# A change to a kernel

A Trainium2 kernel in Tile for eight cores. Each change is traced through the code before it is run; then its result is given, and at the end why.

## The inputs

From the reference program:

~~~python
kernel_name = 'mk_rec_standalone_d1_rec_40f637'
_drawn_inputs = setup_float32
def setup_float32(seed: int = 0):
    np.random.seed(seed)
    _w = jnp.asarray
    def _rec_inputs():
        import jax
        import jax.numpy as jnp
        _rk = jax.random.key(0)
        r_x = 7.22013e-05 + 1.00017 * jax.random.normal(jax.random.fold_in(_rk, 1), (4096, 512), jnp.float32)
        return r_x
    r_x = _rec_inputs()
    def _L0_rec_setup():
        import jax, jax.numpy as jnp
        import numpy as np
        IN, H1, H2, H3, H4, OUT = (512, 2048, 2048, 1024, 512, 1)
        key = jax.random.key(0)
        ks = jax.random.split(key, 12)
        def lin(k, fan_in, fan_out):
            bound = 1.0 / np.sqrt(fan_in)
            k1, k2 = jax.random.split(k)
            W = jax.random.uniform(k1, (fan_out, fan_in), jnp.float32, -bound, bound)
            b = jax.random.uniform(k2, (fan_out,), jnp.float32, -bound, bound)
            return (W, b)
        x = jax.random.normal(ks[0], (16384, IN), jnp.float32)
        cross_w = jnp.ones((IN,), jnp.float32)
        cross_b = jnp.zeros((IN,), jnp.float32)
        W1, b1 = lin(ks[1], IN, H1)
        W2, b2 = lin(ks[2], H1, H2)
        W3, b3 = lin(ks[3], H2, H3)
        W4, b4 = lin(ks[4], H3, H4)
        Wo, bo = lin(ks[5], H4, OUT)
        return {'x': x, 'cross_w': cross_w, 'cross_b': cross_b, 'W1': W1, 'b1': b1, 'W2': W2, 'b2': b2, 'W3': W3, 'b3': b3, 'W4': W4, 'b4': b4, 'Wo': Wo, 'bo': bo}
    _L0_rec_all = _L0_rec_setup()
    _L0_rec_in = {k: v for k, v in _L0_rec_all.items() if k in ('cross_w', 'cross_b', 'W1', 'b1', 'W2', 'b2', 'W3', 'b3', 'W4', 'b4', 'Wo', 'bo', )}
    del _L0_rec_all
    return {
        "r_x": r_x,
        "L0_rec_cross_w": _L0_rec_in["cross_w"],
        "L0_rec_cross_b": _L0_rec_in["cross_b"],
        "L0_rec_W1": _L0_rec_in["W1"],
        "L0_rec_b1": _L0_rec_in["b1"],
        "L0_rec_W2": _L0_rec_in["W2"],
        "L0_rec_b2": _L0_rec_in["b2"],
        "L0_rec_W3": _L0_rec_in["W3"],
        "L0_rec_b3": _L0_rec_in["b3"],
        "L0_rec_W4": _L0_rec_in["W4"],
        "L0_rec_b4": _L0_rec_in["b4"],
        "L0_rec_Wo": _L0_rec_in["Wo"],
        "L0_rec_bo": _L0_rec_in["bo"],
    }
def setup_float32(seed=0):
    import zlib
    import numpy as np
    out = dict(_drawn_inputs(seed))
    spreads = {'L0_rec_cross_w': (1.0, 0.2), 'L0_rec_cross_b': (0.0, 0.8)}
    factors = {'L0_rec_b1': 27.041, 'L0_rec_b2': 8.0, 'L0_rec_b3': 8.0, 'L0_rec_b4': 4.327}
    for name, (base, spread) in spreads.items():
        noise = np.random.default_rng([zlib.crc32(name.encode()), seed]).standard_normal(out[name].shape)
        drawn = base * np.exp(spread * noise) if base else spread * noise
        out[name] = jnp.asarray(drawn.astype(out[name].dtype))
    for name, factor in factors.items():
        out[name] = (out[name] * factor).astype(out[name].dtype)
    return out
def setup_inputs():
    return {k: jnp.asarray(v).astype(jnp.bfloat16) for k, v in setup_float32(0).items()}
~~~

## The kernel

This version passes the check below.

~~~python
from concourse import mybir
BF = mybir.dt.bfloat16
F32 = mybir.dt.float32
ACT = mybir.ActivationFunctionType
ALU = mybir.AluOpType
ET = mybir.EngineType
P = 128
T = 512
H = 256
def input_shard_spec():
    return {"r_x": (("core_a", "core_b", "hbm"), None)}
def kernel(tc, ins, outs):
    nc = tc.nc
    out = outs[0]
    x = ins["r_x"]
    W1, W2, W3, W4 = [ins["L0_rec_W%d" % i] for i in (1, 2, 3, 4)]
    with (
        tc.sbuf_pool(name="const", bufs=1) as cp,
        tc.sbuf_pool(name="raw", bufs=6) as rp,
        tc.sbuf_pool(name="sums", bufs=2) as sp,
        tc.sbuf_pool(name="first", bufs=4) as gp,
        tc.sbuf_pool(name="left", bufs=1) as lp,
        tc.sbuf_pool(name="right", bufs=2) as ip,
        tc.sbuf_pool(name="small", bufs=1) as qp,
        tc.sbuf_pool(name="tmp", bufs=2) as tp,
        tc.sbuf_pool(name="scl", bufs=4) as hp,
        tc.psum_pool(name="ps", bufs=8) as pp,
        tc.manual_schedule(),
    ):
        def bank(dtype=F32, n=T, p=P):
            return pp.tile([p, n], dtype, name="ps", tag="ps")
        def four(t, o, n):
            return t[:, o : o + 4 * n].rearrange("p (k n) -> p k n", k=4)
        xh = ip.tile([P, 8 * T], BF, name="right12", tag="right12")
        xT = [four(xh, s * 4 * H, H) for s in (0, 1)]
        w1 = []
        wlow = rp.tile([P, 8 * T], BF, name="wlow", tag="raw")
        whigh = rp.tile([P, 8 * T], BF, name="whigh", tag="raw")
        def load_w1(r, n):
            t = four(whigh, 4 * (r - 1024), n) if n == T else four(wlow, 4 * r, n)
            nc.sync.dma_start_transpose(out=t, in_=W1[r : r + n, :])
            for m in range(n // P):
                w1.append(t[:, :, m * P : (m + 1) * P])
        nc.sync.dma_start_transpose(out=xT[0][:], in_=x[0:H, :])
        load_w1(0, 256)
        nc.sync.dma_start_transpose(out=xT[1][:], in_=x[H:T, :])
        load_w1(256, 256)
        load_w1(512, 256)
        load_w1(768, 256)
        load_w1(1024, 512)
        load_w1(1536, 512)
        raws = []
        for Wl, pairs in ((W2, 8), (W3, 4)):
            for i in range(pairs):
                t = rp.tile([P, 16, 2 * P], BF, name="raw", tag="raw")
                nc.sync.dma_start_transpose(out=t[:], in_=Wl[i * 256 : (i + 1) * 256, :])
                raws.append(t)
        w4 = rp.tile([P, 8, T], BF, name="w4", tag="raw")
        nc.sync.dma_start_transpose(out=w4[:], in_=W4[:, :])
        crow = cp.tile([8, P], BF, name="crow")
        nc.gpsimd.dma_start(out=crow[0:4, :], in_=ins["L0_rec_cross_w"][:].rearrange("(k p) -> k p", p=P))
        nc.gpsimd.dma_start(out=crow[4:8, :], in_=ins["L0_rec_cross_b"][:].rearrange("(k p) -> k p", p=P))
        ident = cp.tile([64, 64], BF, name="ident")
        nc.gpsimd.memset(ident[:], 1.0)
        nc.gpsimd.affine_select(
            out=ident[:], in_=ident[:], compare_op=ALU.is_equal, fill=0.0, base=0,
            pattern=[[-1, 64]], channel_multiplier=1,
        )
        prow = cp.tile([64, P], BF, name="prow")
        off = {}
        r = 0
        for n in ("b1", "b2", "b3", "b4", "Wo"):
            v = ins["L0_rec_" + n]
            src = v[:, :].flatten() if n == "Wo" else v[:]
            k = src.shape[0] // P
            nc.gpsimd.dma_start(out=prow[r : r + k, :], in_=src.rearrange("(k p) -> k p", p=P))
            off[n] = r
            r += k
        npar = r
        bo = cp.tile([1, 1], BF, name="bo")
        nc.gpsimd.dma_start(out=bo[:], in_=ins["L0_rec_bo"][:].unsqueeze(1))
        z = cp.tile([P, T], BF, name="z")
        nc.vector.memset(z[:], 0.0)
        warm = bank()
        for _ in range(6):
            nc.tensor.matmul(warm[:], lhsT=z[:, 0:P], rhs=z[:], start=True, stop=True)
        zf = cp.tile([P, 1], F32, name="zf")
        nc.scalar.activation(zf[:], z[:, 0:1], ACT.Relu)
        cps = bank(BF, 8)
        nc.tensor.transpose(cps[:], crow[:], ident[0:8, 0:8])
        cwb = cp.tile([P, 8], BF, name="cwb")
        nc.vector.tensor_copy(cwb[:], cps[:])
        cbb = cwb[:, 4:8]
        nc.tensor.matmul(warm[:, 0:H], lhsT=z[:, 0:P], rhs=z[:, 0:H], start=True, stop=True)
        cbf = cp.tile([P, 4], F32, name="cbf")
        nc.vector.tensor_copy(cbf[:], cps[:, 4:8])
        xl = ip.tile([P, 8 * T // 2], F32, name="right12", tag="right12")
        xw1 = xl[:, 0:T].rearrange("p (s t) -> p s t", s=2)
        l1t = xl[:, T : 3 * T]
        h0 = [four(xh, (2 + s) * 4 * H, H) for s in (0, 1)]
        def cross(s):
            xw = bank()
            for k in range(4):
                nc.tensor.matmul(xw[:, 0:H], lhsT=cwb[:, k : k + 1].to_broadcast([P, P]), rhs=xT[s][:, k, :], start=k == 0, stop=k == 3)
            return xw
        def widen(s, xw):
            nc.scalar.activation(xw1[:, s, :], xw[:, 0:H], ACT.Identity, bias=1.0)
        def scale(s, ks):
            for k in ks:
                t = hp.tile([P, H], F32, name="h0t", tag="h0t")
                nc.vector.tensor_tensor(out=t[:], in0=xw1[:, s, :], in1=xT[s][:, k, :], op=ALU.mult)
                if k:
                    nc.scalar.activation(h0[s][:, k, :], t[:], ACT.Identity, bias=cbf[:, k : k + 1])
                else:
                    nc.gpsimd.tensor_scalar(
                        out=h0[s][:, k, :], in0=t[:], scalar1=cbf[:, k : k + 1], scalar2=None, op0=ALU.add
                    )
        par = cp.tile([P, 64], F32, name="par")
        parb = cp.tile([P, 64], BF, name="parb")
        def params():
            pt = bank(BF, 64)
            nc.tensor.transpose(pt[:, :npar], prow[:npar, :], ident[:npar, :npar])
            nc.vector.tensor_copy(par[:, :npar], pt[:, :npar])
            return pt
        c1 = cp.tile([P, 2], F32, name="c1")
        def l1(j, s, rhs):
            ps = bank()
            for m in (0, 1):
                for k in range(4):
                    nc.tensor.matmul(
                        ps[:, m * H : (m + 1) * H], lhsT=w1[2 * j + m][:, k, :], rhs=rhs[s][:, k, :],
                        start=m == k == 0, stop=k == 3, skip_group_check=True,
                    )
            return ps
        def l1_bias():
            ps = bank(n=2)
            for m in (0, 1):
                for k in range(4):
                    nc.tensor.matmul(
                        ps[:, m : m + 1], lhsT=w1[m][:, k, :], rhs=cbb[:, k : k + 1], start=k == 0, stop=k == 3,
                        skip_group_check=True,
                    )
            return ps
        def l1_unscaled(ps, s):
            t = l1t[:, s * T : (s + 1) * T].rearrange("p (m t) -> p m t", m=2)
            nc.vector.tensor_tensor(
                out=t, in0=ps[:].rearrange("p (m t) -> p m t", m=2),
                in1=xw1[:, s : s + 1, :].to_broadcast([P, 2, H]), op=ALU.mult,
            )
            return t
        def half(h, m, c):
            return h[:, m // 2, 2 * c + m % 2, :]
        def l1_evac(src, j, s, bias):
            for m in (0, 1):
                nc.scalar.activation(
                    half(h1, 2 * j + m, s), src[:, m * H : (m + 1) * H], ACT.Relu,
                    bias=bias[:, m : m + 1],
                )
        def l1_b(j):
            b = off["b1"] + 2 * j
            return par[:, b : b + 2]
        FORMS = (
            (0, 0, 1, 1, ALU.add), (1, 0, 0, 0, ALU.subtract), (0, 0, 0, 1, ALU.add), (1, 0, 1, 1, ALU.add),
            (0, 1, 1, 1, ALU.subtract),
        )
        class Right:
            def __init__(self, h, d):
                self.h, self.d = h, d
                self.in12 = None
                self.one = {}
            def t13(self, j):
                nc.vector.tensor_tensor(
                    out=self.d[:, j, 0:2, :], in0=self.h[:, j, 2:4, :], in1=self.h[:, j, 0:3:2, :], op=ALU.subtract
                )
            def t2(self, j):
                nc.vector.tensor_tensor(
                    out=self.d[:, j, 2, :], in0=self.h[:, j, 3, :], in1=self.d[:, j, 0, :], op=ALU.subtract
                )
            def t4(self, j):
                nc.vector.tensor_tensor(
                    out=self.d[:, j, 3, :], in0=self.h[:, j, 1, :], in1=self.d[:, j, 2, :], op=ALU.subtract
                )
            def tops(self, j):
                return [(512, lambda: self.t13(j)), (256, lambda: self.t2(j)), (256, lambda: self.t4(j))]
            def tsum(self, j):
                for n, fn in self.tops(j):
                    fn()
            def ops12(self, k0, k1, lo, hi, eng):
                if self.in12 is None:
                    self.in12 = ip.tile([P, 8 * T], BF, name="right12", tag="right12")[:].rearrange(
                        "p (x k n t) -> p x k n t", x=2, k=4, n=4
                    )
                if k1 > k0 + 1:
                    o = self.in12[:, lo, k0:k1]
                    h = self.h[:, 2 * k0 : 2 * k1, lo, :].rearrange("p (k r) (c t) -> p k r c t", r=2, c=2)
                else:
                    o = self.in12[:, lo:hi, k0]
                    h = self.h[:, 2 * k0 : 2 * k1, lo:hi, :].rearrange("p r x (c t) -> p x r c t", c=2)
                return self.four(o, h, eng)
            def ops(self, x, k0, k1, eng):
                if x not in self.one:
                    n = "right%d" % x
                    self.one[x] = (ip if x == 5 else lp).tile([P, 4 * T], BF, name=n, tag=n)[:].rearrange("p (k n t) -> p k n t", k=4, n=4)
                d = (self.h if x == 3 else self.d)[:, 2 * k0 : 2 * k1, {5: 0, 4: 3, 3: 3}[x], :].rearrange("p (k r) (c t) -> p k r c t", r=2, c=2)
                return self.four(self.one[x][:, k0:k1], d, eng)
            def inner12(self, *a):
                for n, fn in self.ops12(*a):
                    fn()
            def four(self, o, b, eng):
                n = o.shape[1] * P
                sub = lambda o, x, y: lambda: eng.tensor_tensor(out=o, in0=x, in1=y, op=ALU.subtract)
                return [
                    (2 * n, sub(o[:, :, 0:2, :], b[:, :, :, 1, :], b[:, :, 0, :, :])),
                    (n, sub(o[:, :, 2, :], b[:, :, 1, 1, :], o[:, :, 0, :])),
                    (n, sub(o[:, :, 3, :], b[:, :, 1, 0, :], o[:, :, 2, :])),
                ]
        h1 = cp.tile([P, 8, 4, H], BF, name="h1")
        da, db = [cp.tile([P, 8, 4, H], BF, name=n) for n in ("da", "db")]
        R1 = Right(h1, da)
        class WSums:
            def __init__(self, t):
                self.t, self.n = t, t.shape[1] // 2
                self.s = {}
                self.a = [[t[:, c::2, r * P : (r + 1) * P] for c in (0, 1)] for r in (0, 1)]
            def sum(self, n, eng):
                pool = gp if n == 1 else sp
                self.s[n] = pool.tile([P, 8, P], BF, name="s%d" % n, tag="s%d" % n)
                a, s = self.a, self.get
                i0, i1, op = {
                    1: lambda: (a[1][0], a[1][1], ALU.add), 2: lambda: (s(1), a[0][0], ALU.subtract),
                    3: lambda: (a[0][0], a[1][0], ALU.subtract), 4: lambda: (a[0][1], s(2), ALU.subtract),
                }[n]()
                eng.tensor_tensor(out=s(n), in0=i0, in1=i1, op=op)
            def get(self, n):
                return self.s[n][:, : self.n, :]
        class Left:
            def __init__(self, wa, wb, kind, tag=None, place=None):
                self.w, self.kind = (wa, wb), kind
                self.x = x = 2 if kind == 12 else 1
                tag = tag or "left%d" % kind
                if place is None:
                    place = (ip if tag == "left5" else lp).tile([P, 4 * x * T], BF, name=tag, tag=tag)[:]
                self.s = place.rearrange(
                    "p (n k x m) -> p n k x m", n=4, k=4, x=x
                )
            def a(self, i, r):
                w = self.w[i]
                if self.kind in (3, 5):
                    return w.get({3: 4, 5: 1}[self.kind])[:, r::2, :].unsqueeze(2)
                m, lo = {4: (P, 1), 2: (0, 1)}.get(self.kind, (0, 0))
                t = w.t[:, :, m : m + P].rearrange("p (k r x) m -> p r k x m", r=2, x=2)
                return t[:, r, :, lo : lo + self.x, :]
            def sum(self, n, eng):
                s, a = self.s, self.a
                i0, i1, op = {
                    1: lambda: (a(1, 0), a(1, 1), ALU.add), 2: lambda: (s[:, 0], a(0, 0), ALU.subtract),
                    3: lambda: (a(0, 0), a(1, 0), ALU.subtract), 4: lambda: (a(0, 1), s[:, 1], ALU.subtract),
                }[n]()
                eng.tensor_tensor(out=s[:, n - 1], in0=i0, in1=i1, op=op)
        COL, STEP, HOP = 0.000512, 0.068, 0.1
        def cost(n):
            return STEP + n * 0.00052
        class Flow:
            def __init__(self, ve):
                self.pe, self.ve, self.ae = 0.0, ve, 0.0
                self.jobs, self.outs, self.n, self.free, self.spare, self.direct = [], [], 0, True, 0.2, False
            def job(self, key, n, fn, at=0.0, prio=0):
                self.chain(key, [(n, fn)], at, prio)
            def chain(self, key, ops, at=0.0, prio=0, n=None, after=()):
                if n is None:
                    self.n += 1
                    n = self.n
                self.jobs.append((prio, n, key, cost(ops[0][0]), at, ops, after))
                self.jobs.sort(key=lambda j: j[:2])
            def run(self, j):
                self.jobs.remove(j)
                prio, n, key, c, at, ops, after = j
                self.need(*after)
                ops[0][1]()
                self.ve = max(self.ve, at) + c
                if ops[1:]:
                    self.chain(key, ops[1:], self.ve + 0.13, prio, n)
            def need(self, *keys):
                while True:
                    todo = [j for j in self.jobs if j[2] in keys]
                    if not todo:
                        return
                    self.run(min(todo, key=lambda j: (j[4] > self.ve, j[0], j[1])))
            def fill(self, upto):
                while self.jobs:
                    ready = [j for j in self.jobs if j[4] <= self.ve and not any(i[2] in j[6] for i in self.jobs)]
                    if not ready:
                        at = min(j[4] for j in self.jobs if j[4] > self.ve)
                        if at >= upto:
                            return
                        self.ve = at
                        continue
                    if self.ve + ready[0][3] > upto + 0.05 * len(self.jobs) - 0.15:
                        return
                    self.run(ready[0])
            def vec(self, r, n, out, in0, in1, op=ALU.add):
                if not self.direct:
                    self.fill(r)
                nc.vector.tensor_tensor(out=out, in0=in0, in1=in1, op=op)
                self.ve = max(self.ve, r) + cost(n)
            def copy(self, o, i, r=None):
                r = max(r or 0.0, self.pe) + HOP
                if self.free:
                    self.flush(r)
                nc.scalar.copy(o, i)
                n = i.shape[-1]
                self.ae = max(self.ae, r) + 0.05 + n * 0.00083
                return self.ae + HOP
            def out(self, r, fn, then, late):
                self.outs.append((r, fn, then, late))
                self.outs.sort(key=lambda o: o[0])
            def emit(self, o):
                self.outs.remove(o)
                t, fn, then, late = o
                fn()
                self.ae = max(self.ae, t) + 0.37
                then(self.ae + HOP)
            def flush(self, r):
                while self.outs and max(self.ae, self.outs[0][0]) + 0.37 <= r - self.spare:
                    self.emit(self.outs[0])
            def flush_ready(self):
                while self.outs and self.outs[0][0] <= self.pe:
                    self.emit(self.outs[0])
            def flush_late(self):
                for o in [o for o in self.outs if o[3]]:
                    self.emit(o)
            def flush_all(self, late=True):
                for o in [o for o in self.outs if late or not o[3]]:
                    self.emit(o)
        F = Flow(0.0)
        def f32t(name):
            return tp.tile([P, H], F32, name=name, tag=name)
        def small(name):
            return qp.tile([P, P], F32, name=name, tag=name)
        def matmuls(ps, lhs, rhs, ks, n, start):
            for k in ks:
                nc.tensor.matmul(
                    ps, lhsT=lhs(k), rhs=rhs(k), start=start and k == 0, stop=k == n - 1, skip_group_check=True
                )
                F.pe += rhs(k).shape[-1] * COL
        def inner(x, X, L, R, i):
            al, ar, bl, br = [X[p][:, q * P : (q + 1) * P] for p in "ab" for q in (0, 1)]
            lone = x in (2, 3, 4)
            S = lambda n: lambda k: L.s[:, n - 1, k, i, :]
            A = lambda p, r: lambda k: L.a(p, r)[:, k, i, :]
            src = R.d[:, :, 0, :] if x == 5 else R.d[:, :, 3, :] if x == 4 else R.h[:, :, 3 if x == 3 else x - 1, :]
            B = lambda r, c: lambda k: src[:, 2 * k + r, c * P : (c + 1) * P]
            D = lambda n: lambda k: (R.one[x] if x > 2 else R.in12[:, x - 1])[:, k, {1: 0, 3: 1, 2: 2, 4: 3}[n], :]
            if x == 3:
                pu, t = f32t("c7"), f32t("c7")
                f, u2 = t[:, 0:P], t[:, P:H]
            else:
                f, u2 = [small("%s%d" % (n, x)) for n in ("f", "w")]
                pu = qp.tile([P, H if lone else P], F32, name="u%d" % x, tag="u%d" % x)
            mul = lambda ps, lhs, rhs, start=False: matmuls(ps, lhs, rhs, range(4), 4, start)
            u1 = pu[:, P:H] if lone else pu[:]
            mul(bl, A(0, 0), B(0, 0), lone)
            F.copy(pu[:, 0:P] if lone else al, bl)
            yield
            mul(ar, S(1), D(1))
            F.copy(f[:], ar)
            yield
            mul(bl, S(2), D(2))
            F.copy(u1, bl)
            yield
            mul(al, A(0, 1), B(1, 0))
            yield
            if not lone:
                mul(ar, S(4), B(1, 1))
                F.vec(F.pe + HOP, P, ar, u1, ar)
                yield
            mul(bl, S(3), D(3))
            t = F.copy(u2[:], bl)
            yield
            if lone:
                mul(ar, S(4), B(1, 1))
                yield
            mul(bl, A(1, 1), D(4))
            if lone:
                F.vec(F.pe + HOP, H, X["a"], pu[:], X["a"])
            F.vec(max(t, F.pe + HOP), P, br, u2[:], f[:])
            yield
        class Pair:
            def __init__(self, key, ws, R, hn, i, b0, X):
                self.key, self.ws, self.R, self.hn, self.i, self.X = key, ws, R, hn, i, X
                self.lo, self.hi = 2 * i, 2 * i + 1
                self.bl, self.bh = [par[:, b0 + m : b0 + m + 1] for m in (self.lo, self.hi)]
                self.t = {}
                self.at = {}
                self.start2 = True
                self.place = {}
            def mul(self, m, ps, start, ks=None):
                ws, h, d, t = self.ws, self.R.h, self.R.d, self.ws.t
                s = {3: 4, 5: 1, 6: 2, 7: 3}.get(m)
                F.need((self.key, s))
                lhs = {
                    1: lambda k: t[:, 2 * k, 0:P], 2: lambda k: t[:, 2 * k + 1, 0:P],
                    4: lambda k: t[:, 2 * k + 1, P : 2 * P],
                }.get(m, lambda k: ws.get(s)[:, k, :])
                rhs = {
                    1: lambda k: h[:, k, 0, :], 2: lambda k: h[:, k, 1, :], 3: lambda k: h[:, k, 3, :],
                    4: lambda k: d[:, k, 3, :], 5: lambda k: d[:, k, 0, :], 6: lambda k: d[:, k, 2, :],
                    7: lambda k: d[:, k, 1, :],
                }[m]
                matmuls(ps, lhs, rhs, ks or range(ws.n), ws.n, start)
            def out(self, r, c, src, t):
                def fn():
                    nc.scalar.activation(
                        self.place.get((r, c), half(self.hn, self.hi if r else self.lo, c)), src, ACT.Relu,
                        bias=self.bh if r else self.bl,
                    )
                F.out(t, fn, lambda t: self.done(r, c, t), (r, c) == (1, 0))
            def done(self, r, c, t):
                pass
            def hold(self, n):
                self.t[n] = f32t("c%d" % n)
                self.at[n] = F.copy(self.t[n][:], self.X[1 if n > 5 else n], None)
            def add(self, r, c, n, src, t):
                y = hp.tile([P, H], F32, name="y", tag="h0t")
                F.vec(max(t, self.at[n]), H, y[:], self.t[n][:], src)
                self.out(r, c, y[:], F.ve + HOP + 0.3)
            def add12(self):
                y = hp.tile([P, H], F32, name="y", tag="h0t")
                F.vec(self.at[6], H, y[:], self.t[6][:], self.X[5])
                F.vec(F.pe + HOP, H, y[:], y[:], self.X[3])
                self.out(0, 1, y[:], F.ve + HOP + 0.3)
            def step(self, m, part=None):
                n = self.ws.n
                ks = {None: range(n), 0: range(n // 2), 1: range(n // 2, n)}[part]
                X = self.X[{1: 1, 5: 5, 2: 2, 6: 1, 3: 5, 7: 1, 4: 1}[m]]
                self.mul(m, X, m in (1, 5) or m == 2 and self.start2, ks)
                if part == 0:
                    return
                if m in (6, 7):
                    self.hold(m)
                if m == 3:
                    self.add(0, 1, 6, X, F.pe + HOP)
                if m == 7:
                    self.add(1, 1, 7, self.t[5][:], 0.0)
                if m == 4:
                    self.out(1, 0, X, F.pe + HOP)
        x0w = cross(0)
        widen(0, x0w)
        p00 = l1(0, 0, xT)
        x1w = cross(1)
        p01 = l1(0, 1, xT)
        scale(0, (0, 1))
        widen(1, x1w)
        scale(0, (2, 3))
        scale(1, (0,))
        pt = params()
        scale(1, (1, 2, 3))
        pb1 = l1_bias()
        b = off["b1"]
        nc.vector.tensor_tensor(out=c1[:], in0=pb1[:], in1=par[:, b : b + 2], op=ALU.add)
        nc.vector.tensor_copy(parb[:, :npar], pt[:, :npar])
        h2 = cp.tile([P, 8, 4, H], BF, name="h2")
        scratch = h2[:].rearrange("p j n t -> p (j n) t")
        rsum = scratch[:, 0:10, :].rearrange("p (a k) t -> p a k t", k=2)
        def l1_rsums():
            for o, s0, k0, s1, k1, op in ((0, 0, 0, 1, 1, ALU.add), (1, 0, 1, 0, 0, ALU.subtract), (2, 1, 0, 1, 1, ALU.subtract)):
                nc.vector.tensor_tensor(out=rsum[:, o], in0=h0[s0][:, k0::2, :], in1=h0[s1][:, k1::2, :], op=op)
            nc.vector.tensor_tensor(
                out=scratch[:, 6:10, :], in0=h0[0][:], in1=h0[1][:], op=ALU.add
            )
        class Seven:
            def __init__(self, J, row, eng):
                self.J = J
                self.lsum = lsum = scratch[:, row : row + 5, :].rearrange("p n (k m) -> p n k m", k=2)
                self.la = la = [[w1[2 * J + r][:, c::2, :] for c in (0, 1)] for r in (0, 1)]
                for n in (3, 2, 0, 4, 1):
                    f = FORMS[n]
                    eng.tensor_tensor(out=lsum[:, n], in0=la[f[0]][f[1]], in1=la[f[2]][f[3]], op=f[4])
            def mul(self, n, ps, start):
                lsum, la = self.lsum, self.la
                lhs, rhs = {
                    1: (lsum[:, 0], rsum[:, 0]), 2: (lsum[:, 3], h0[0][:, 0::2, :]), 3: (la[0][0], rsum[:, 2]),
                    4: (la[1][1], rsum[:, 1]), 5: (lsum[:, 2], h0[1][:, 1::2, :]),
                    6: (lsum[:, 1], [rsum[:, 3, 0, :], rsum[:, 4, 0, :]]), 7: (lsum[:, 4], [rsum[:, 3, 1, :], rsum[:, 4, 1, :]]),
                }[n]
                for k in (0, 1):
                    nc.tensor.matmul(
                        ps[:, 0:H], lhsT=lhs[:, k, :], rhs=rhs[k] if n > 5 else rhs[:, k, :],
                        start=start and k == 0, stop=k == 1, skip_group_check=True,
                    )
            def out(self, r, c, src):
                m = 2 * self.J + r
                b = off["b1"] + m
                nc.scalar.activation(half(h1, m, c), src, ACT.Relu, bias=par[:, b : b + 1])
            def begin(self):
                self.pb, self.pa, self.pc = bank(), bank(), bank()
                self.mul(2, self.pb, True)
                self.mul(5, self.pa, True)
                self.mul(1, self.pc, True)
                self.v = hp.tile([P, H], F32, name="lv", tag="h0t")[:]
                nc.scalar.copy(self.v, self.pb[:, 0:H])
            def sum1(self):
                nc.vector.tensor_tensor(out=self.v, in0=self.v, in1=self.pa[:, 0:H], op=ALU.add)
            def sum2(self):
                nc.vector.tensor_tensor(out=self.v, in0=self.pc[:, 0:H], in1=self.v, op=ALU.subtract)
            def middle(self):
                self.mul(4, self.pb, False)
                self.mul(3, self.pa, False)
            def middle_out(self):
                self.out(1, 0, self.pb[:, 0:H])
                self.out(0, 1, self.pa[:, 0:H])
            def end(self):
                self.mul(7, self.pb, False)
                self.mul(6, self.pa, False)
            def end_sums(self):
                self.u = [hp.tile([P, H], F32, name="lu", tag="h0t") for r in (0, 1)]
                for u, ps in zip(self.u, (self.pb, self.pa)):
                    nc.vector.tensor_tensor(out=u[:], in0=self.v, in1=ps[:, 0:H], op=ALU.add)
            def end_out(self):
                for r in (0, 1):
                    self.out(r, r, self.u[r][:])
        def tsums(*js):
            for fn in (R1.t13, R1.t2, R1.t4):
                for j in js:
                    fn(j)
        s3 = Seven(3, 10, nc.gpsimd)
        r0 = l1_unscaled(p00, 0)
        r1 = l1_unscaled(p01, 1)
        l1_evac(l1(1, 0, h0), 1, 0, l1_b(1))
        l1_evac(r0.rearrange("p m t -> p (m t)"), 0, 0, c1)
        l1_evac(l1(2, 0, h0), 2, 0, l1_b(2))
        l1_evac(r1.rearrange("p m t -> p (m t)"), 0, 1, c1)
        l1_rsums()
        s5 = Seven(5, 15, nc.vector)
        e1, e2 = l1(1, 1, h0), l1(2, 1, h0)
        s3.begin()
        s3.sum1()
        s3.sum2()
        l1_evac(e1, 1, 1, l1_b(1))
        l1_evac(e2, 2, 1, l1_b(2))
        e = l1(4, 0, h0)
        s3.middle()
        s3.middle_out()
        tsums(0, 1)
        s5.begin()
        l1_evac(e, 4, 0, l1_b(4))
        s5.sum1()
        R1.t13(2)
        s5.sum2()
        R1.t2(2)
        R1.t4(2)
        l1_evac(l1(4, 1, h0), 4, 1, l1_b(4))
        s3.end()
        s3.end_sums()
        s5.middle()
        s5.middle_out()
        s3.end_out()
        R1.tsum(4)
        R1.t13(3)
        l1_evac(l1(6, 0, h0), 6, 0, l1_b(6))
        s5.end()
        s5.end_sums()
        s5.end_out()
        R1.t2(3)
        R1.t4(3)
        W = [WSums(r) for r in raws] + [WSums(w4[:, :, 0 : 2 * P])]
        first, second = Left(W[0], W[1], 1, "left5"), Left(W[0], W[1], 2, "right4")
        R1.inner12(0, 1, 0, 1, nc.gpsimd)
        R1.inner12(1, 2, 0, 1, nc.gpsimd)
        BANKS = {4: "1a 5a 1b 2a 5b 4a", 5: "1a 1b 5a 5b 4a 2a 3a"}
        def banks(g):
            x = {}
            for n in BANKS.get(g, "1a 5a 5b 2a 1b").split():
                b = bank()
                m, p = int(n[0]), n[1]
                x.setdefault(m, {})[p] = b[:, 0:H]
                if m in (2, 3, 4):
                    x[m]["b"] = b[:, H:T]
            return x
        def clear(n, p):
            q = P * (p == "a")
            F.copy(nx[n][p][:, q : q + P], z[:, 0:P])
        l1_evac(l1(6, 1, h0), 6, 1, l1_b(6))
        R1.inner12(2, 3, 0, 1, nc.gpsimd)
        R1.t13(5)
        W[0].sum(1, nc.vector)
        R1.t2(5)
        R1.t4(5)
        W[1].sum(1, nc.vector)
        e = [l1(7, c, h0) for c in (0, 1)]
        nx = banks(0)
        l1_evac(e[0], 7, 0, l1_b(7))
        clear(1, "b")
        clear(1, "a")
        l1_evac(e[1], 7, 1, l1_b(7))
        R1.inner12(3, 4, 0, 1, nc.vector)
        tsums(6, 7)
        for s, order in ((first, (1, 2, 4, 3)), (second, (1, 2, 3, 4))):
            for n in order:
                s.sum(n, nc.gpsimd)
        R2, R3 = Right(h2, db), Right(h1[:, 0:4], da)
        def wsum(w, n, prio=0, at=0.0):
            if w < 13:
                F.job((w, n), 1024 if w < 12 else 512, lambda: W[w].sum(n, nc.vector), max(at, F.pe), prio)
        wsum(0, 2)
        wsum(0, 4)
        F.ve = 2.0
        F.chain(("i2", 0), R1.ops12(0, 4, 1, 2, nc.vector), 3.75)
        for w, n in ((1, 2), (1, 4), (0, 3), (1, 3), (2, 1), (3, 1)):
            wsum(w, n, 0, 3.9 if w < 2 else 3.0 * w - 1.4)
        F.chain(("i5", 0), R1.ops(5, 0, 4, nc.vector), 3.9, 1)
        PLAIN = "6a0 11a c1b c5b 6a1 3a 11b 6b 7a 3b "
        HEAD = "1 5 2 1 5 2 1 5 2 1 5 2 1 5 2 1 5 2 c1a c5a 1 5 2 "
        ORDER = {
            0: "1 2 5a0 5b0 1 5a1 1 1 1 c5a 5b1 c1a 3a0 c5b 1 6a0 1 6a1 2 c1b 3a1 2 6b0 2 6b1 2 3b0 2 3b1 2 11a 11b 7a 7b 4a r 4b",
            3: HEAD + PLAIN + "f 7b f 4a f 4b0",
            4: "1 5 4B 1 1 5 1 5 1 5 5 2 1 5 2 c1a c5a 1 5 2 6a0 c1b c5b 2 6a1 2 3a0 2 3a1 2 11a 4 6b0 4 11b 6b1 4 3b0 4 "
            "3b1 4 7a0 4 7a1 4 7b 21a 21b",
        }
        ORDER[5] = (
            "1 5 2 1 5 2 1 5 2 3 1 5 2 3 1 5 2 3 1 5 2 3 c1a c5a 4 1 5 2 3 6a0 4 11a c1b c5b 3 6a1 4 11b 3 6b0 4 12a "
            "6b1 4 12b 7a0 4 7a1 4 21a f 7b f 21b"
        )
        USUAL = HEAD + PLAIN + "7b 4a r 4b"
        lfour = rp.tile([P, 8 * T], BF, name="lfour", tag="raw")
        L = pair = None
        for g in range(6):
            R, Rn, base, bn = (R1, R2, 0, "b2") if g < 4 else (R2, R3, 8, "b3")
            ws = 2 * g, 2 * g + 1
            X = nx
            before = pair
            pair = {
                p: Pair(w, W[w], R, Rn.h, w - base, off[bn], {n: X[n][p] for n in X}) for p, w in zip("ab", ws)
            }
            pair["b"].start2 = False
            def rights(Rn=Rn, pair=pair, last=g in (3, 5), deep=g < 4):
                seen, done = {"a": set(), "b": set()}, set()
                k = pair["a"].i // 2
                js = {p: pair[p].i for p in pair}
                pr = -1 if last else 1
                def once(key, has, t, ops, after=()):
                    if key not in done and has:
                        done.add(key)
                        F.chain(key, ops(), t, pr, after=after)
                def all_seen(*blocks):
                    return all(seen[p].issuperset(blocks) for p in "ab")
                def got(p, r, c, t):
                    seen[p].add((r, c))
                    j = js[p]
                    trio, every = seen[p].issuperset([(0, 0), (0, 1), (1, 1)]), len(seen[p]) == 4
                    once(("t", j), trio, t, lambda: Rn.tops(j)[:2])
                    once(("t4", j), every, t, lambda: Rn.tops(j)[2:], (("t", j),))
                    if not deep:
                        return
                    ts, t4s = [tuple((n, j) for j in js.values()) for n in ("t", "t4")]
                    if last:
                        for x in (1, 2):
                            once(("i%d" % x, 1, k), all_seen((x - 1, 0)), t, lambda: Rn.ops12(k, k + 1, x - 1, x, nc.vector))
                    else:
                        once(("i12", 1, k), all_seen((0, 0), (1, 0)), t, lambda: Rn.ops12(k, k + 1, 0, 2, nc.vector))
                    once(("i4", 1, k), done.issuperset(t4s), t, lambda: Rn.ops(4, k, k + 1, nc.vector), t4s)
                    once(("i5", 1, k), done.issuperset(ts), t, lambda: Rn.ops(5, k, k + 1, nc.vector), ts)
                for p in pair:
                    pair[p].done = lambda r, c, t, p=p: got(p, r, c, t)
            rights()
            if g == 0:
                chain = {1: inner(1, X[1], first, R, 0), 2: inner(2, X[2], second, R, 0)}
            else:
                chain = {x: inner(x, X[x], L[n], R, i) for x, n, i in ((1, 12, 0), (2, 12, 1), (5, 5, 0), (4, 4, 0), (3, 3, 0)) if x in X}
            if g == 1:
                F.need(("i5", 0))
            if g == 4:
                F.flush_all(False)
                F.need(
                    *[(n, 1, k) for n in ("i1", "i12", "i5") for k in range(4)], *[("t", j) for j in range(8)]
                )
            if g < 5:
                a, b = W[2 * g + 2], W[2 * g + 3]
                N = {n: Left(a, b, n) for n in (12, 5)}
                if g > 2:
                    if g == 4:
                        more = ip.tile([P, 8 * T], BF, name="right12", tag="right12")
                        R2.one[3] = more[:, 0 : 4 * T].rearrange("p (k n t) -> p k n t", k=4, n=4)
                        N[3] = Left(a, b, 3, None, more[:, 4 * T : 8 * T])
                    N[4] = Left(a, b, 4, None, lfour[:, 4 * (g - 3) * T : 4 * (g - 2) * T])
            def lefts(n, ks):
                for k in ks:
                    N[n].sum(k, nc.gpsimd)
            def left_jobs(n, ks, at):
                s = N[n]
                F.chain(("l", n, g + 1), [(512 * s.x, lambda k=k: s.sum(k, nc.vector)) for k in ks], at)
            if 0 < g < 5:
                F.need((2 * g + 2, 1), (2 * g + 3, 1))
                lefts(5, (1, 2, 4, 3))
            if g == 0:
                lefts(12, (1, 2, 4, 3))
                left_jobs(5, (1, 2, 4, 3), 7.5)
            if g == 1:
                F.need((2, 1), (3, 1))
            F.need(("l", 5, g))
            for w in (2 * g + 4, 2 * g + 5):
                wsum(w, 1, 0, F.pe + (4.0, 10.5 if g == 2 else 8.0)[w % 2] if g else (11.2, 15.2)[w % 2])
            turns = {n: 0 for n in range(8)}
            for o in ORDER.get(g, USUAL).split():
                if o == "r":
                    F.flush_late()
                elif o == "f":
                    F.flush_ready()
                elif len(o) == 1:
                    n = int(o)
                    if g == 0 and n == 2 and turns[n] == 1:
                        F.need(("i2", 0))
                    if g == 4 and n == 2 and not turns[n]:
                        F.flush_all()
                        F.need(
                            *[("i2", 1, k) for k in range(4)]
                        )
                        F.chain(("i3", 1), R2.ops(3, 0, 4, nc.vector), F.pe + 1.0)
                    if n == 3 and not turns[3]:
                        F.need((10, 4), (11, 4), ("i3", 1), ("l", 3, 5))
                    if n == 4 and not turns[4]:
                        F.need(*[("t4", j) for j in range(8)], *[("i4", 1, k) for k in range(4)], ("l", 4, g))
                    next(chain[n])
                    turns[n] += 1
                elif o == "4B":
                    before["b"].step(4, 1)
                    F.chain(("l", 4, 4), [(512, lambda k=k, s=L[4]: s.sum(k, nc.vector)) for k in (1, 2, 4, 3)], F.pe)
                elif o[0] == "c":
                    pair[o[2]].hold(int(o[1]))
                elif o[:2] in ("11", "12", "21"):
                    q = pair[o[2]]
                    if o[1] == "2":
                        q.add12()
                        wsum(q.key + 2, 4)
                    elif o[0] == "1":
                        q.add(0, 0, 1, q.X[2], F.pe + HOP)
                    else:
                        q.add(1, 0, 7, q.X[4], F.pe + HOP)
                else:
                    m, q = int(o[0]), pair[o[1]]
                    F.spare = 0.2 if (g, o) != (2, "7b") else 0.45
                    F.direct = (g, o) == (3, "7b")
                    q.step(m, int(o[2]) if len(o) > 2 else None)
                    F.spare, F.direct = 0.2, False
                    if o == {0: "3b1", 4: "3a1"}.get(g, "6b") and g < 5:
                        nx = banks(g + 1)
                        slots = BANKS.get(g + 1, "1a 5a 5b 2a 1b").split()
                        todo = [(int(s[0]), s[1]) for s in slots if s[0] in "15"]
                        soon = [(int(s[0]), s[1]) for s in slots[: 2 if g == 4 else 3] if s[0] in "15"]
                    if g < 5:
                        when = {"6b": 2, "7a": 2, "3b1": 2} if g < 4 else {"3b0": 1, "7a0": 1, "7a1": 4}
                        for _ in range(when.get(o, 0)):
                            if todo and (todo[0] in soon or o[0] == "7"):
                                clear(*todo.pop(0))
                    s = {6: 2, 3: 4, 7: 3}.get(m)
                    if s and not o[2:] == "0":
                        wsum(q.key + 2, s, 0, F.pe + 5.0 * (g == 3 and o in ("3b", "7a", "7b")))
                    if (g, o) == (4, "3b1"):
                        F.chain(
                            ("l", 3, 5), [(512, lambda k=k, s=N[3]: s.sum(k, nc.vector)) for k in (1, 2, 3, 4)], F.pe, 0, None,
                            ((10, 4), (11, 4)),
                        )
            if 0 < g < 5:
                lefts(12, (1, 2, 4, 3))
            if g == 4:
                lefts(4, (1, 2, 4, 3))
            L = N
        F.flush_all()
        F.fill(1e9)
        h3 = R3.h
        def relu(o, i, m, eng):
            b = par[:, off["b4"] + m : off["b4"] + m + 1]
            if eng == 0:
                nc.scalar.activation(o, i, ACT.Relu, bias=b)
            else:
                nc.vector.tensor_scalar(out=o, in0=i, scalar1=b, scalar2=0.0, op0=ALU.add, op1=ALU.max)
        wo = off["Wo"]
        one = cp.tile([P, P], BF, name="one")
        nc.gpsimd.memset(one[:], 0.0)
        nc.gpsimd.memset(one[:, 0:1], 1.0)
        h21 = qp.tile([P, H], BF, name="f2", tag="f2")
        def column(t, m):
            nc.gpsimd.memset(t[:], 0.0)
            nc.gpsimd.tensor_copy(t[:, 0:1], parb[:, wo + m : wo + m + 1])
            return t
        wo3 = column(cp.tile([P, P], BF, name="wo3"), 3)
        wo1 = column(qp.tile([P, P], BF, name="w2", tag="w2"), 1)
        bof = cp.tile([1, 1], F32, name="bof")
        nc.gpsimd.tensor_copy(bof[:], bo[:])
        r4 = ip.tile([P, 2 * T], F32, name="right5", tag="right5")[:].rearrange("p (j n t) -> p j n t", j=1, n=4)
        rz = lp.tile([P, 4 * T], F32, name="left12", tag="left12")
        r42 = rz[:, 0 : 2 * T]
        zt = rz[:, 2 * T : 4 * T]
        zz = [[zt[:, (2 * j + i) * H : (2 * j + i + 1) * H] for i in (0, 1)] for j in (0, 1)]
        z4 = qp.tile([P, T], BF, name="u4", tag="u4")
        l4 = bank()
        def block2(ks):
            for k in ks:
                nc.tensor.matmul(
                    l4[:], lhsT=w4[:, k, 2 * P : 3 * P], rhs=h3[:, k // 2, k % 2 :: 2, :], start=k == 0, stop=k == 7
                )
        block2((0, 1, 2, 3, 4, 6))
        def early():
            relu(r42[:, 0:T], l4[:], 2, 0)
            for c in (0, 1):
                nc.vector.tensor_scalar(
                    out=zz[0][c], in0=r42[:, c * H : (c + 1) * H], scalar1=par[:, wo + 2 : wo + 3],
                    scalar2=None, op0=ALU.mult,
                )
        seen = [0, 0]
        def weigh(m, c):
            n = seen[c]
            seen[c] += 1
            last = n or not c
            nc.vector.scalar_tensor_tensor(
                out=z4[:, c * H : (c + 1) * H] if last else zz[1][c], in0=half(r4, m, c),
                scalar=par[:, wo + m : wo + m + 1], in1=zz[n][c], op0=ALU.mult, op1=ALU.add,
            )
        Q = H // 2
        pieces = [slice(0, H), slice(H, H + Q), slice(H + Q, T)]
        h4 = [cp.tile([P, sl.stop - sl.start], BF, name="h4_%d" % i) for i, sl in enumerate(pieces)]
        def block3(i):
            sl = pieces[i]
            n = sl.stop - sl.start
            ps = bank()
            lo = sl.start % H
            for k in range(8):
                nc.tensor.matmul(
                    ps[:, 0:n], lhsT=w4[:, k, 3 * P : 4 * P], rhs=half(h3, k, sl.start // H)[:, lo : lo + n], start=k == 0, stop=k == 7
                )
            relu(h4[i][:], ps[:, 0:n], 3, i == 2)
        X = {n: bank()[:, 0:H] for n in (1, 5, 2)}
        q = Pair(12, W[12], R3, r4, 0, off["b4"], X)
        q.place[1, 0] = h21[:]
        F.free = False
        q.step(1)
        q.hold(1)
        q.step(2)
        q.add(0, 0, 1, X[2], 0.0)
        block2((5, 7))
        q.step(5)
        q.hold(5)
        early()
        q.step(6)
        F.flush_all()
        block3(1)
        q.step(3)
        weigh(0, 0)
        q.step(7)
        F.flush_all()
        weigh(0, 1)
        block3(0)
        weigh(1, 1)
        q.step(4)
        F.flush_all()
        block3(2)
        py = [bank() for _ in pieces]
        def out_z(i, first):
            sl = pieces[i]
            nc.tensor.matmul(
                py[i][:, 0 : sl.stop - sl.start], lhsT=one[:], rhs=z4[:, sl], start=first, stop=not first
            )
        def out_h(i, first):
            n = pieces[i].stop - pieces[i].start
            nc.tensor.matmul(py[i][:, 0:n], lhsT=wo3[:], rhs=h4[i][:], start=first, stop=not first)
        out_h(1, True)
        out_z(1, False)
        out_h(0, True)
        nc.tensor.matmul(py[0][:, 0:H], lhsT=one[:], rhs=z4[:, 0:H], start=False, stop=False)
        nc.tensor.matmul(py[0][:, 0:H], lhsT=wo1[:], rhs=h21[:], start=False, stop=True)
        out_z(2, True)
        out_h(2, False)
        mine = cp.tile([1, T], BF, name="mine")
        for i in (1, 0, 2):
            sl = pieces[i]
            n = sl.stop - sl.start
            if i == 0:
                nc.scalar.activation(mine[:, sl], py[i][0:1, 0:n], ACT.Identity, bias=bof[:])
            else:
                nc.vector.tensor_scalar(out=mine[:, sl], in0=py[i][0:1, 0:n], scalar1=bof[:], scalar2=None, op0=ALU.add)
        every = cp.tile([1, 8, T], BF, name="every")
        with tc.collective(replica_groups=[list(range(8))], shared_outs=[every[:]], sems=1) as cc:
            (recv,) = cc.sems
            inc = cc.remote_dma_broadcast_einops(every[:], mine[:], remote_sem=recv, repeat="R p f -> S p R f")
            cc.wait_inc(recv, inc, acquire=[every[:]])
        nc.sync.dma_start(out=out[:, :].flatten().rearrange("(o t) -> o t", o=1), in_=every[:].rearrange("p r f -> p (r f)"))
~~~

## The check

Each version is built for the chip and then run in the instruction-level simulator with its race detector on. The run must end, and the outputs must be finite and agree with the reference within bounds. A version can fail by a data race, a semaphore race, a deadlock, NaN or inf, wrong values, a read of memory that it has not written, or a refusal by the build. The simulator fills memory that was never written with NaN and refuses most reads of bytes that still belong to an earlier tile. Tile gives a tile its slot at its first write; tiles of one tag take their slots in the order in which the code first writes them, while other ready work may be reordered; a deadlock over slots is found when the kernel is built.

## Change 1, to the kernel above

~~~diff
--- before.py
+++ after.py
@@ -392,7 +392,7 @@
                 self.bl, self.bh = [par[:, b0 + m : b0 + m + 1] for m in (self.lo, self.hi)]
                 self.t = {}
                 self.at = {}
-                self.start2 = True
+                self.start2, self.split = True, False
                 self.place = {}
             def mul(self, m, ps, start, ks=None):
                 ws, h, d, t = self.ws, self.R.h, self.R.d, self.ws.t
@@ -438,7 +438,7 @@
                     return
                 if m in (6, 7):
                     self.hold(m)
-                if m == 3:
+                if m == 3 and not self.split:
                     self.add(0, 1, 6, X, F.pe + HOP)
                 if m == 7:
                     self.add(1, 1, 7, self.t[5][:], 0.0)
@@ -612,7 +612,8 @@
         PLAIN = "6a0 11a c1b c5b 6a1 3a 11b 6b 7a 3b "
         HEAD = "1 5 2 1 5 2 1 5 2 1 5 2 1 5 2 1 5 2 c1a c5a 1 5 2 "
         ORDER = {
-            0: "1 2 5a0 5b0 1 5a1 1 1 1 c5a 5b1 c1a 3a0 c5b 1 6a0 1 6a1 2 c1b 3a1 2 6b0 2 6b1 2 3b0 2 3b1 2 11a 11b 7a 7b 4a r 4b",
+            0: "2 1 5a0 5b0 1 5a1 1 1 c5a 5b1 1 c1a 3a0 c5b 1 3a1 6a0 1 6a1 12a 2 c1b 6b0 2 6b1 2 3b0 2 3b1 2 7a0 2 12b 11a 11b 7a1 "
+            "7b 4a r 4b",
             3: HEAD + PLAIN + "f 7b f 4a f 4b0",
             4: "1 5 4B 1 1 5 1 5 1 5 5 2 1 5 2 c1a c5a 1 5 2 6a0 c1b c5b 2 6a1 2 3a0 2 3a1 2 11a 4 6b0 4 11b 6b1 4 3b0 4 "
             "3b1 4 7a0 4 7a1 4 7b 21a 21b",
@@ -633,6 +634,7 @@
                 p: Pair(w, W[w], R, Rn.h, w - base, off[bn], {n: X[n][p] for n in X}) for p, w in zip("ab", ws)
             }
             pair["b"].start2 = False
+            pair["a"].split = pair["b"].split = g == 0
             def rights(Rn=Rn, pair=pair, last=g in (3, 5), deep=g < 4):
                 seen, done = {"a": set(), "b": set()}, set()
                 k = pair["a"].i // 2
@@ -729,7 +731,10 @@
                     pair[o[2]].hold(int(o[1]))
                 elif o[:2] in ("11", "12", "21"):
                     q = pair[o[2]]
-                    if o[1] == "2":
+                    if o[1] == "2" and g == 0:
+                        q.add(0, 1, 6, q.X[5], F.pe + HOP)
+                        wsum(q.key + 2, 4)
+                    elif o[1] == "2":
                         q.add12()
                         wsum(q.key + 2, 4)
                     elif o[0] == "1":
@@ -753,7 +758,7 @@
                             if todo and (todo[0] in soon or o[0] == "7"):
                                 clear(*todo.pop(0))
                     s = {6: 2, 3: 4, 7: 3}.get(m)
-                    if s and not o[2:] == "0":
+                    if s and not o[2:] == "0" and (g or m != 3):
                         wsum(q.key + 2, s, 0, F.pe + 5.0 * (g == 3 and o in ("3b", "7a", "7b")))
                     if (g, o) == (4, "3b1"):
                         F.chain(
~~~

### Trace

1. Diff, hunk by hunk.
 - `Pair.__init__`: adds the flag `split`, False by default.
 - `Pair.step`: `add(0, 1, 6, ...)` after block 3 is skipped when `split` is set. It reads tile `c6` and bank `X[5]`.
 - `ORDER[0]`: new token list for group 0. It touches banks 1a, 5a, 5b, 2a and 1b, tiles `c1/c5/c6/c7`, and every test that compares the token string `o`.
 - `split` is set to True for both pairs when g is 0.
 - Tokens `12a`/`12b` in group 0 now call `q.add(0, 1, 6, q.X[5], ...)` and queue `wsum(q.key + 2, 4)`.
 - The generic `wsum` after a step skips m = 3 in group 0.

2. Do both generators get the right number of turns? `inner` yields seven times, whether `lone` or not. In the new list "1" occurs at the head, after `5b0`, twice after `5a1`, after `5b1`, after `c5b` and after `6a0`, which is seven. "2" occurs first, then after `12a`, `6b0`, `6b1`, `3b0`, `3b1` and `7a0`, again seven. No StopIteration arises.

3. Is bank 1a complete when `c1a` holds it? For x = 1 the turns are bl, ar, bl, al, ar (with the vector add of `u1`), bl, then bl/br. Five "1" tokens precede `c1a`, and the fifth finishes `ar`; `al` is finished by the fourth. `c1b` comes after the seventh. Both holds therefore read finished sums. `6a0` accumulates into 1a only after `c1a`, and Tile orders the copy before that write.

4. Does putting "2" first read anything not ready? Its first turn is `mul(bl, A(0, 0), B(0, 0), lone)`, with start True. It reads raw `W[0].t` and `h1`, all written earlier in the text. The second "2" still sees `turns[2] == 1` and runs `F.need(("i2", 0))` before `R.in12[:, 1]` is read. This closes.

5. Does the split add find its operands? `12a` needs `at[6]` and `t[6]`. `hold(6)` runs in `6a1`, just before `12a`, and block 3 of pair a ended with `3a1`. For b, `6b1` and `3b1` both precede `12b`. The old path in `step` would have met `3a1` before `6a1` in the new list, with a missing key, and `not self.split` removes it. The operands are an fp32 SBUF tile and one PSUM bank, so VectorE takes only one tensor from PSUM, as the PSUM page of the Trainium skill asks.

6. Are the weight sums still queued? `wsum(q.key + 2, 4)` now comes from `12a`/`12b`, keys 2 and 3. Block 6 queues sum 2 at `6a1`/`6b1`, before sum 4 which reads `s(2)`. Block 7 queues sum 3 at `7a1` and `7b`. Each sum is queued once.

7. Do the `11a`/`11b` adds read a finished bank 2a? The seventh "2" adds `pu` onto `X["a"]` and writes `br`, and `12b 11a 11b` follow it. `7a1`, which calls `hold(7)`, comes after these. `t[5]` was set by `c5a`. This closes.

8. What depends on the token strings themselves? When `o == "3b1"` in group 0, `nx = banks(1)` runs. `BANKS` has no entry for 1, so the slots are "1a 5a 5b 2a 1b". Hence `todo = [(1,a),(5,a),(5,b),(1,b)]` and `soon = [(1,a),(5,a),(5,b)]`.
 The clears come from `when = {"6b": 2, "7a": 2, "3b1": 2} if g < 4`, looked up with `when.get(o, 0)`.
 With the old list: `3b1` gives two clears, 1a and 5a; `7a` gives two more, 5b and 1b. All four are done.
 With the new list: `3b1` clears 1a and 5a. Block 7 of pair a is now `7a0` and `7a1`, and neither is a key of that dictionary; those keys appear only in the other one, for g = 4. `7b`, `4a` and `4b` are no keys either. `6b0`/`6b1` are no keys and come before `todo` exists. Group 0 thus ends with `todo = [(5,b),(1,b)]`.

9. Could group 1 finish those clears? Its list is `USUAL`. The first token with a nonzero count is `6b`, and at that token `nx = banks(2)` and a fresh `todo` are built just before the clear loop. The two leftover entries are dropped. In any case the first "1" and "5" of group 1 come long before `6b`. No other call of `clear` covers group 1's 1b and 5b.

10. Are the clears needed? `clear(1, "b")` writes zeros to columns 0 to 127 of 1b, which `inner` calls `bl`. Group 1's first token "1" runs `mul(bl, A(0, 0), B(0, 0), lone)` with x = 1, so `lone` is False and every matmul has `start=False`. The first "5" does the same on 5b. No start matmul on those banks comes earlier: in group 1 `HEAD` holds only inner turns and holds, and later blocks 6, 3, 7 and 4 have start False too.
 The PSUM page says that a matmul without the first flag adds where the written bit is set and overwrites only where it is clear.

11. Might the bits be clear, making the missing zeros harmless? Group 0 holds five banks and group 1's 1a and 5a take two more slots, so 1b takes the remaining slot and 5b one that group 0 gives back. Shortly before `banks(0)` every slot had carried fp32 matmuls of `l1` or `Seven` covering columns 0:H; both accumulate later groups after one start, leaving bits set on columns 0 to 127. Group 0's own banks likewise end with matmuls over 0:H (5a and 5b from blocks 5 and 3), or quarter by quarter in bank 2a. Bit-clearing bf16 transposes (`cps`, `pt`) lie well before those uses. So the bits of `bl` are set, and the matmul adds onto bytes that still belong to an earlier tile.

12. Does anything hang over slots instead? Group 0's banks 2a, 5a and 5b have their last readers in `12a`, `12b`, `11a` and `11b`, all issued before group 1's first "5". The slots come free without depending on group 1, so no cycle appears.

13. Weighing. The regrouped adds and sums hold up. The fault is that `7a` became `7a0`/`7a1`, which silently drops the zeroing of 5b and 1b for group 1. It is certain on every schedule, and the first event is the accumulate into 1b's `bl`. The check refuses a read of bytes of an earlier tile, so that is expected before any wrong value reaches the output; wrong sums are the second possibility.

Verdict before the run: it reads memory that it has not written, or goes out of bounds (chance of passing: 3 in 100).

### Result

The version read memory that it had not written, or went out of bounds.

~~~text
concourse.bass_interp.WorkerFailure: Worker process crashed during simulation: 1 (exit code 1), 2 (exit code 1), 3 (exit code 1), 4 (exit code 1), 5 (exit code 1), 6 (exit code 1), 7 (exit code 1), 8 (exit code 1)
Worker 1 raised RuntimeError: Attempt to read data for psum tensor ps_667 (id: 34) accessed memory that's potentially conflicting with
- ps_480 (line 31, id: 24)
(The other workers' errors are in this exception's `raised`, and on stderr.)
~~~

## Trying a fix

Step 8 found it: `7a0 ... 7a1` match no key of the `g < 4` dictionary, so the clears of 5b and 1b vanish. `ps_667` (id 34) is a bank tile reached over bytes still held by `ps_480` (id 24, allocated at line 31, inside `bank`). Key "7a1" must supply both clears.

~~~diff
--- before.py
+++ after.py
@@ -754,5 +754,5 @@
                         soon = [(int(s[0]), s[1]) for s in slots[: 2 if g == 4 else 3] if s[0] in "15"]
                     if g < 5:
-                        when = {"6b": 2, "7a": 2, "3b1": 2} if g < 4 else {"3b0": 1, "7a0": 1, "7a1": 4}
+                        when = {"6b": 2, "7a": 2, "7a1": 2, "3b1": 2} if g < 4 else {"3b0": 1, "7a0": 1, "7a1": 4}
                         for _ in range(when.get(o, 0)):
                             if todo and (todo[0] in soon or o[0] == "7"):
~~~

At `7a1` the list `todo` holds exactly (5,b) and (1,b), and `o[0] == "7"` admits both. The adds of `12a`, `12b`, `11a` and `11b` are already issued, so group 0's banks 5a, 5b and 2a can give up slots, and no cycle should form. Groups 1 to 3 have no token `7a1`. The remaining risk is a second fault in the regrouped adds, or a slot wait that the two extra first writes bring. Chance of passing: 92 in 100.

The patched version passed the check.

The run confirms that zeroing 5b and 1b at `7a1` is enough for the check; the patched version was not run on a chip. It cures the fault and keeps the whole change: the two clears that the old list made at `7a` now follow the second half of that block. Nothing of the regrouping is given up, and no other `g < 4` list needs the key. The run does not tell which bank `ps_667` is.

## Why change 1 failed

The deciding rule is the PSUM page's in the Trainium skill: a matmul without the first flag adds where the written bit is set. Before the change the whole token `7a` met its key, so `bl` in 1b and 5b was zero before group 1's `start=False` matmuls. A zero seed is right whether the bit is set or clear. A chip would add stale sums where bits are set (not run).

The trace in hindsight. The forecast was right. Step 8 decided it, by running the clear schedule under the old and the new token list; steps 9 and 10 closed the ways out and hold. Step 11 rests partly on a guess, that every slot had carried matmuls over 0:H and which slot 1b takes; the message fits set bits. Step 13 left the choice between a refused read and wrong sums, and the result settles that. The pass of the patched version bears out steps 2 to 7 and 12 on the regrouped adds, sums and slots. Whether `ps_667` is 1b or 5b stays open.

To carry over. When a change splits or renames schedule tokens, look up each new string in every table and comparison keyed by the old one; here `when.get(o, 0)` dropped the zeroing that PSUM banks accumulated with `start=False` depend on.
